# A change to a kernel

A Trainium2 kernel in raw Bass. Each change is traced through the code before it is run; then its result is given, and at the end why.

## The kernel

This version passes the check below. Parts that the changes do not touch are left out, as marked.

~~~python
from contextlib import ExitStack
import concourse.bass as bass
from concourse import mybir
F32 = mybir.dt.float32
F32R = mybir.dt.float32r
ALU = mybir.AluOpType
ACT = mybir.ActivationFunctionType
AX = mybir.AxisListType
P = 128
H, DH = 8, 16
MAIN, PROD8, ONE, LIN = 128, 128, 136, 137
FEAT, DUP, HEAD = 153, 153, 160
SIG, DEN = 16, 17
VS = DH + 1
KV = P + H * VS
REST = FEAT - MAIN
LN_EPS, DEN_EPS, NORM_EPS = 1e-5, 1e-5, 1e-12
FRONT, MIDDLE, FFN, TAIL = range(4)
RING = (
    ("stateT", MIDDLE, 0), ("restT", MIDDLE, 1), ("xT", FRONT, 2), ("acc0", MIDDLE, 0), ("acc1", MIDDLE, 1),
    ("kv0", FRONT, 3), ("kv1", FRONT, 2), ("kv2", FRONT, 3), ("kv3", FRONT, 2), ("qT", FRONT, 0), ("out", MIDDLE, 1),
    ("sq0", FRONT, 2), ("sq1", FRONT, 1), ("rest0", FRONT, 3), ("sq2", FRONT, 0), ("sq3", FRONT, 2), ("sq4", FRONT, 1),
    ("rest1", FRONT, 3), ("sq5", FRONT, 0), ("sq6", FRONT, 2), ("state", FRONT, 1), ("sq7", FRONT, 3))
FPS = (
    ("a0", FFN, 0), ("b0", FFN, 1), ("a1", FFN, 2), ("b1", FFN, 3), ("a2", FFN, 0), ("b2", FFN, 1), ("a3", FFN, 2),
    ("b3", FFN, 3), ("yT", TAIL, 0), ("two0", FFN, 1), ("two1", FFN, 2), ("two2", FFN, 3), ("two3", FFN, 0),
    ("three0", FFN, 1), ("three1", FFN, 3), ("three2", FFN, 2), ("x1T", MIDDLE, 0), ("three3", FFN, 1), ("y", FFN, 3))
def is_positive(count):
    return not isinstance(count, int) or count > 0
def bank_of(table, what):
    return next(b for w, _, b in table if w == what)
def writes_before(table, batches, t, what, bank=None):
    if not isinstance(t, int):
        full = max(stage for _, stage, _ in table)
        per_step = sum(bank in (None, b) for _, _, b in table)
        return per_step * (t - full) + writes_before(table, batches, full, what, bank)
    at = [w for w, _, _ in table].index(what)
    return sum(bank in (None, b) and (step < t or n < at) and 0 <= step - stage < batches
               for step in range(t + 1) for n, (_, stage, b) in enumerate(table))
def build(nc, x, w_q, w_kv, w_out, w1t, w2t, h1t, h2t, w3t, scales, consts, sel_d, out):
    B, N, D = x.shape
    HID = w1t.shape[1]
    NT = N // P
    KT = HID // P
    assert D == P and H * DH == P and NT == 4 and KT == 4 and B % 2 == 0
    x_d = x.rearrange("b (p j) d -> b p j d", j=NT)
    out_d = out.rearrange("b (p j) d -> b p j d", j=NT)
    with ExitStack() as ctx:
        def sb(name, shape, dt=F32):
            return ctx.enter_context(nc.sbuf_tensor(name, shape, dt))
        def sem(name):
            return ctx.enter_context(nc.semaphore(name))
        ring = ctx.enter_context(nc.psum_tensor("ring", [P, 4, 512], F32))
        fps = ctx.enter_context(nc.psum_tensor("fps", [P, 4, 512], F32))
# ... lines 55 to 74 left out
        WN = oh2 + KT * HID
        LOADS = (2, 1, 1, 1)
        w_parts = ((0, o3), (o3, oh1), (oh1, oh2), (oh2, WN))
        middle_of_rest = oh1 + 3 * N + 5 * N // 2
        CHECKS = ((0, o3, 0), (o3, oh1, 1), (oh1, oh1 + 3 * N, 2), (oh1 + 3 * N, middle_of_rest, 3),
                  (middle_of_rest, WN, 3))
        w_hi = sb("w_hi", [P, WN], F32R)
        w_raw = sb("w_raw", [P, WN])
        x_b = [sb(f"x_b{p}", [P, NT, D]) for p in range(2)]
        sq = sb("sq", [P, NT, D])
        ss = sb("ss", [P, NT])
        ssc = sb("ssc", [P, NT])
        rn = sb("rn", [P, NT])
        xn = sb("xn", [P, NT, D])
        xnT_hi = sb("xnT_hi", [P, N], F32R)
        xnT_lo = sb("xnT_lo", [P, N], F32R)
        v_one = sb("v_one", [P, NT, H, 2 * DH])
# ... lines 92 to 94 left out
        qT = [sb(f"qT{g}", [P, N], F32R) for g in range(2)]
# ... lines 96 to 116 left out
        z, o_b = (gate_zo[:, n * N:(n + 1) * N].rearrange("p (j d) -> p j d", j=NT) for n in (2, 3))
# ... lines 118 to 127 left out
        sel_ready = sem("sel_ready")
        qkv_w_loaded, w_out_loaded = sem("qkv_w_loaded"), sem("w_out_loaded")
        ffn_w_loaded = [sem(f"ffn_w_loaded{n}") for n in range(4)]
        x_loaded = [sem(f"x_loaded{p}") for p in range(2)]
        stored = sem("stored")
        consts_set = sem("consts_set")
        qkv_w_ready = sem("qkv_w_ready")
# ... lines 135 to 137 left out
        sq_ready, ss_ready, ssc_ready, rn_ready, xn_ready = (
            sem(n) for n in ("sq_ready", "ss_ready", "ssc_ready", "rn_ready", "xn_ready"))
        x_hi_ready, q_hi_ready, q_lo_ready = sem("x_hi_ready"), sem("q_hi_ready"), sem("q_lo_ready")
        ring_full = sem("ring_full")
        ring_free = [sem(f"ring_free{b}") for b in range(4)]
# ... lines 143 to 157 left out
        def peeled(step, t):
            step(t, t % 2, *(0 <= t - stage < B for stage in range(4)))
        def steps_from_2(eng, step):
            peeled(step, 2)
            with eng.Fori(0, B // 2 - 2) as r:
                for half in range(2):
                    step(2 * r + 3 + half, (1 + half) % 2, True, True, True, True)
            for t in range(B - 1, B + 3):
                peeled(step, t)
        def written(table, t, what):
            return writes_before(table, B, t, what) + 1
        def read(table, t, what):
            return writes_before(table, B, t, what, bank_of(table, what)) + 1
        def is_step(t, n):
            return isinstance(t, int) and t == n
# ... lines 173 to 178 left out
        def low_bits(a, b):
            return w_raw[:, a:b].bitcast(mybir.dt.uint16).rearrange("p (n two) -> p n two", two=2)[:, :, 0]
# ... lines 181 to 186 left out
            return eng.tensor_tensor(out, fixed, moved, ALU.mult)
        @block.sync
        def _(sp):
            sp.dma_start(x_b[0][:, :, :], x_d[0]).then_inc(x_loaded[0], 16)
            sp.dma_start(w_qkv_raw[:, 0:2 * P], w_kv).then_inc(qkv_w_loaded, 16)
            sp.dma_start(w_qkv_raw[:, 2 * P:], w_q).then_inc(qkv_w_loaded, 16)
            def load_ffn_weights(part, *weights):
                for o, w in weights:
                    k, n = w.shape[0] // P, w.shape[1]
                    sp.dma_start(w_raw[:, o:o + k * n].rearrange("p (k n) -> p k n", k=k),
                                 w.rearrange("(k p) n -> p k n", p=P)).then_inc(ffn_w_loaded[part], 16)
            def step(t, par, front, middle, ffn, tail):
                if front and not is_step(t, B - 1):
                    if middle:
                        sp.wait_ge(ring_free[bank_of(RING, "out")], read(RING, t, "out"))
                    sp.dma_start(x_b[1 - par][:, :, :],
                                 x_d[bass.ds(t + 1, 1)].rearrange("b p j d -> (b p) j d")
                                 ).then_inc(x_loaded[1 - par], 16)
                if tail:
                    sp.wait_ge(out_ready, t - 2)
                    sp.dma_start(out_d[bass.ds(t - 3, 1)].rearrange("b p j d -> (b p) j d"), o_b[:, :, :])\
                        .then_inc(stored, 16)
            load_ffn_weights(0, (o1, w1t), (o2, w2t))
            load_ffn_weights(1, (o3, w3t))
            sp.dma_start(sel_raw[:, :], sel_d).then_inc(sel_loaded, 16)
            peeled(step, 0)
            load_ffn_weights(2, (oh1, h1t))
            load_ffn_weights(3, (oh2, h2t))
            sp.dma_start(w_o[:, :], w_out).then_inc(w_out_loaded, 16)
            peeled(step, 1)
            steps_from_2(sp, step)
            sp.wait_ge(stored, 16 * B)
        @block.tensor
        def _(pe):
            def bank_wait(table, free, t, what):
                before = read(table, t, what) - 1
                if is_positive(before):
                    pe.wait_ge(free[bank_of(table, what)], before)
            def transpose_x(t):
                pe.wait_ge(xn_ready, t + 1)
                bank_wait(RING, ring_free, t, "xT")
                for j in range(NT):
                    mm = nc.tensor.transpose(ring[:, bank_of(RING, "xT"), j * P:(j + 1) * P], xn[:, j, :], ident)
                mm.then_inc(ring_full, 1)
                if is_step(t, 0):
                    keep_busy(256)
                    keep_busy(256)
            def project_kv(t, j):
                if j == 0:
                    pe.wait_ge(ring_free[bank_of(RING, "xT")], read(RING, t, "xT"))
                    if is_step(t, 0):
                        pe.wait_ge(qkv_w_ready, 7)
                bank_wait(RING, ring_free, t, f"kv{j}")
                for n, (x_part, w_part) in enumerate(((xnT_hi, w_qkv_hi), (xnT_hi, w_qkv_lo), (xnT_lo, w_qkv_hi))):
                    mm = nc.tensor.matmul(ring[:, bank_of(RING, f"kv{j}"), 0:KV], x_part[:, j * P:(j + 1) * P],
                                          w_part[:, 0:KV], start=(n == 0), stop=(n == 2))
                mm.then_inc(ring_full, 1)
            def project_q(t):
                bank_wait(RING, ring_free, t, "qT")
                for n, (x_part, w_part) in enumerate(((xnT_hi, w_qkv_hi), (xnT_hi, w_qkv_lo), (xnT_lo, w_qkv_hi))):
                    mm = nc.tensor.matmul(ring[:, bank_of(RING, "qT"), :], w_part[:, KV:], x_part[:, :],
                                          start=(n == 0), stop=(n == 2))
                mm.then_inc(ring_full, 1)
            def wait_q_lo(t, g):
                if g == 0:
# ... lines 252 to 282 left out
            def transpose_state(t):
                pe.wait_ge(ring_free[bank_of(RING, "state")], read(RING, t - 1, "state"))
                bank_wait(RING, ring_free, t, "stateT")
                for g in range(2):
                    mm = nc.tensor.transpose(ring[:, bank_of(RING, "stateT"), g * P:(g + 1) * P],
                                             st[:, g, 0:MAIN], ident)
                mm.then_inc(ring_full, 1)
            def transpose_rest(t):
                pe.wait_ge(st_rest_ready, t)
                bank_wait(RING, ring_free, t, "restT")
                nc.tensor.transpose(ring[:, bank_of(RING, "restT"), 0:P],
                                    st_rest[:, :, :, :].rearrange("p g j f -> p (g j f)"), ident).then_inc(ring_full, 1)
# ... lines 295 to 335 left out
            def layer1(t, m, in_full):
                for what, o in ((f"a{m}", o1), (f"b{m}", o2)):
                    bank_wait(FPS, f_free, t, what)
                    if what == "a0":
                        pe.wait_ge(f_free[bank_of(FPS, "x1T")], read(FPS, t - 1, "x1T"))
                    product(bank_of(FPS, what), o + m * P, x1T[0][:, :], x1T[1][:, :], True, True, in_full)\
                        .then_inc(f_full, 1)
# ... lines 343 to 357 left out
            def layer2(t, m, tiles, in_full):
                hidden(t, f"two{m}", oh1, HID, 0, None, m, tiles, in_full)
            def layer3(t, m, tiles, in_full):
                hidden(t, f"three{m}", oh2, HID, 1, "two", m, tiles, in_full)
# ... lines 362 to 370 left out
            def steps_with(in_full):
                def step(t, par, front, middle, ffn, tail):
# ... lines 373 to 393 left out
                    if middle:
                        transpose_state(t)
                        transpose_rest(t)
                    if front:
                        transpose_x(t)
                    if ffn:
                        layer1(t, 2, in_full)
                        layer1(t, 3, in_full)
# ... lines 402 to 471 left out
            def keep_busy(columns):
                ones = v_one[:, :, :, :].rearrange("p j h e -> p (j h e)")
                nc.tensor.matmul(fps[:, 0, 0:columns], ones[:, 0:P], ones[:, 0:columns], start=True, stop=True)
# ... lines 475 to 503 left out
                steps_from_2(pe, steps_with(False))
        @block.scalar
        def _(act):
            def square(t, par):
                act.wait_ge(x_loaded[par], 8 * (t + 2 - par))
                if is_positive(t):
                    act.wait_ge(ss_ready, t)
                nc.scalar.activation(sq[:, :, :], x_b[par][:, :, :], ACT.Square).then_inc(sq_ready, 1)
            def ring_copy(t, what, out, in_, scale=1.0, last=True):
                act.wait_ge(ring_full, written(RING, t, what))
                op = nc.scalar.activation(out, in_, ACT.Copy, scale=scale)
                if last:
                    op.then_inc(ring_free[bank_of(RING, what)], 1)
            def x_hi(t):
                act.wait_ge(ring_full, written(RING, t, "xT"))
                nc.scalar.activation(xnT_hi[:, :], ring[:, bank_of(RING, "xT"), :], ACT.Copy).then_inc(x_hi_ready, 1)
            def copy_kv(t, j):
                bank = ring[:, bank_of(RING, f"kv{j}"), :]
                k = bank[:, 0:P].rearrange("p (h e) -> p h e", e=DH)
                v = bank[:, P:KV].rearrange("p (h e) -> p h e", e=VS)
                ring_copy(t, f"kv{j}", phi_k[:, j, :, LIN:LIN + DH], k, last=False)
                ring_copy(t, f"kv{j}", phi_k[:, j, :, DUP:HEAD], k[:, :, 0:HEAD - DUP], last=False)
                ring_copy(t, f"kv{j}", v_one[:, j, :, 0:VS], v)
            def copy_q(t):
                act.wait_ge(ring_full, written(RING, t, "qT"))
                bank = ring[:, bank_of(RING, "qT"), :]
                nc.scalar.activation(qT[0][0:64, :], bank[0:64, :], ACT.Copy).then_inc(q_hi_ready, 1)
                nc.scalar.activation(qT[1][64:P, :], bank[64:P, :], ACT.Copy).then_inc(q_hi_ready, 1)
            def square_sums(t, *tiles):
                for f in tiles:
                    act.wait_ge(ring_full, written(RING, t, f"sq{f}"))
                    bank = bank_of(RING, f"sq{f}")
                    nc.scalar.activation(phiT[:, f, :], ring[:, bank, :], ACT.Square).then_inc(ring_free[bank], 1)
            def square_rest(t, g):
                bank = bank_of(RING, f"rest{g}")
                act.wait_ge(ring_full, written(RING, t, f"rest{g}"))
                nc.scalar.activation(restq[g][:, :], ring[:, bank, :], ACT.Square, bias=shift_c)\
                    .then_inc(ring_free[bank], 1)
# ... lines 542 to 544 left out
            def weights_low_bits(n):
                a, b, part = CHECKS[n]
                for loaded in range(1, part + 1):
                    act.wait_ge(ffn_w_loaded[loaded], 16 * LOADS[loaded])
                if n > 1:
                    act.wait_ge(lo_sums_ready, n - 1)
                unused = hid[1][1][:, :, :].rearrange("p k n -> p (k n)")
                nc.scalar.activation(unused[:, 0:b - a], low_bits(a, b), ACT.Copy, accum_out=lo_sums[:, n:n + 1])\
                    .then_inc(lo_sums_ready, 1)
# ... lines 554 to 556 left out
            def load_table(function, source=half_c):
                nc.scalar.activation(table_use[:, :], source, function)
            def silu(t, m):
                act.wait_ge(f_full, written(FPS, t, f"a{m}"))
                if m >= 2:
                    act.wait_ge(f_free[bank_of(FPS, f"b{m - 2}")], read(FPS, t, f"b{m - 2}"))
                nc.scalar.activation(gate[:, m % 2, :], fps[:, bank_of(FPS, f"a{m}"), :], ACT.Silu,
                                     scale=s1_c[:, m:m + 1]).then_inc(f_free[bank_of(FPS, f"a{m}")], 1)
# ... lines 565 to 567 left out
            def gelu(t, layer, m):
                what = f"{('two', 'three')[layer]}{m}"
                act.wait_ge(f_full, written(FPS, t, what))
                scale = (hs1_c, hs2_c)[layer][:, m:m + 1]
                bank = bank_of(FPS, what)
                nc.scalar.activation(hid[1 - layer][0][:, m, :], fps[:, bank, :], ACT.Gelu, scale=scale)\
                    .then_inc(gelu_hi_ready, 1)
                nc.scalar.activation(fps[:, bank, :], fps[:, bank, :], ACT.Gelu, scale=scale)\
                    .then_inc(gelu_ready, 1)
            def copy_y(t):
                act.wait_ge(f_full, written(FPS, t, "y"))
                nc.scalar.activation(yT[:, :], fps[:, bank_of(FPS, "y"), :], ACT.Copy, scale=s3_c)\
                    .then_inc(f_free[bank_of(FPS, "y")], 1)
            def step(t, par, front, middle, ffn, tail):
                if is_step(t, 2):
                    square_sums(1, 2)
                    silu(t, 0)
                    square_sums(1, 3)
                    silu(t, 1)
                    square(2, 0)
                    square_sums(1, 4)
                    square_rest(1, 1)
                    square_sums(1, 5, 6)
# ... lines 591 to 600 left out
                if middle:
                    ring_copy(t, "stateT", w_main[:, :], ring[:, bank_of(RING, "stateT"), 0:2 * P], half_c)
                    ring_copy(t, "restT", w_rest[:, :], ring[:, bank_of(RING, "restT"), 0:P])
                if front:
                    x_hi(t)
                if is_step(t, 0):
                    act.wait_ge(sel_loaded, 16)
                    nc.scalar.activation(sel[:, :], sel_raw[:, :], ACT.Copy).then_inc(sel_ready, 1)
                if is_step(t, 1):
                    weights_low_bits(3)
# ... lines 611 to 626 left out
                    copy_q(t)
                if front:
                    copy_kv(t, 3)
                if ffn:
                    gelu(t, 0, 0)
                    gelu(t, 0, 1)
                if front and not is_step(t, 0):
                    copy_q(t)
                if ffn:
                    gelu(t, 0, 2)
                    gelu(t, 0, 3)
                if is_step(t, 1):
                    load_table(ACT.Silu)
                if front:
                    square_sums(t, 0, 1)
                if ffn:
# ... lines 643 to 648 left out
                    square_sums(t, 2)
                if ffn:
                    gelu(t, 1, 1)
                if front and not is_step(t, 1) and not is_step(t, B - 1):
                    square(t + 1, 1 - par)
                if front and not is_step(t, 1):
                    square_sums(t, 3)
                if ffn:
# ... lines 657 to 670 left out
                if middle and not is_step(t, 1):
                    load_table(ACT.Silu)
            act.dma_start(col[:, :], scales).then_inc(scales_loaded, 16)
            act.dma_start(const[:, :], consts).then_inc(consts_loaded, 16)
            act.wait_ge(consts_set, 1)
            load_table(ACT.Square, v_one[:, 0, 0, 0:1])
            square(0, 0)
            weights_low_bits(1)
            act.wait_ge(consts_loaded, 16)
            peeled(step, 0)
            peeled(step, 1)
            act.wait_ge(scales_loaded, 16)
            steps_from_2(act, step)
        @block.vector
        def _(dve):
            def sum_squares(t):
                dve.wait_ge(sq_ready, t + 1)
                nc.vector.tensor_reduce(ss[:, :], sq[:, :, :], AX.X, ALU.add).then_inc(ss_ready, 1)
                dve.wait_ge(ss_ready, t + 1)
                if is_positive(t):
                    dve.wait_ge(rn_ready, t)
                nc.vector.tensor_scalar(ssc[:, :], ss[:, :], NORM_EPS ** 2, 1.0 / D, ALU.max, ALU.mult)\
                    .then_inc(ssc_ready, 1)
            def phi_k_main(t, j):
                dve.wait_ge(ring_free[bank_of(RING, f"kv{j}")], read(RING, t, f"kv{j}"))
                products(nc.vector, j).then_inc(phi_k_ready, 1)
            def x_lo(t):
                bank = bank_of(RING, "xT")
                dve.wait_ge(x_hi_ready, t + 1)
                nc.vector.tensor_tensor(xnT_lo[:, :], ring[:, bank, :], xnT_hi[:, :].bitcast(F32), ALU.subtract)\
                    .then_inc(ring_free[bank], 1)
            def q_lo(t, *groups):
                bank = bank_of(RING, "qT")
                if 0 in groups:
                    dve.wait_ge(q_hi_ready, 2 * t + 1)
                    nc.vector.tensor_tensor(qT[0][64:P, :], ring[0:64, bank, :], qT[0][0:64, :].bitcast(F32),
                                            ALU.subtract).then_inc(q_lo_ready, 1)
                if 1 in groups:
                    dve.wait_ge(q_hi_ready, 2 * t + 2)
                    nc.vector.tensor_tensor(qT[1][0:64, :], ring[64:P, bank, :], qT[1][64:P, :].bitcast(F32),
                                            ALU.subtract).then_inc(ring_free[bank], 1)
            def normalise(t):
                for g in range(2):
                    bank = bank_of(RING, f"acc{g}")
                    dve.wait_ge(ring_full, written(RING, t, f"acc{g}"))
                    nc.vector.transpose(num_tok[:, g * N:(g + 1) * N], ring[:, bank, :]).then_inc(ring_free[bank], 1)
                num = num_tok.rearrange("p (g b e) -> p g b e", g=2, e=32)
# ... lines 718 to 728 left out
            def norm_scale(n, sm, mv2, rs, s_mv, s_rs, dst, ready):
                dve.wait_ge(s_mv, n + 1)
                dve.wait_ge(s_rs, n + 1)
                for j in range(NT):
                    op = nc.vector.tensor_scalar(dst[:, j, :], sm[:, j, :], mv2[:, j, 0:1], rs[:, j:j + 1],
                                                 ALU.subtract, ALU.mult)
                op.then_inc(ready, 1)
            def sum_x1(t, par):
                bank = bank_of(RING, "out")
                dve.wait_ge(ring_full, written(RING, t, "out"))
                nc.vector.tensor_tensor(x1p[:, :, :].rearrange("p j d -> p (j d)"),
                                        x_b[par][:, :, :].rearrange("p j d -> p (j d)"), ring[:, bank, :],
                                        ALU.add).then_inc(ring_free[bank], 1)
                dve.wait_ge(ring_free[bank], read(RING, t, "out"))
                for j in range(NT):
                    nc.vector.bn_stats(stats[:, j, :], x1p[:, j, :])
                dve.drain()
                for j in range(NT):
                    op = nc.vector.bn_aggr(mv[:, j, :], stats[:, j, :])
                op.then_inc(mv_ready, 1)
                dve.wait_ge(mv_ready, t)
                nc.vector.tensor_scalar(veps[:, :], mv[:, :, 1], LN_EPS, None, ALU.add).then_inc(veps_ready, 1)
            def sum_z(t, par):
                bank = bank_of(FPS, "yT")
                if is_positive(t - 3):
                    dve.wait_ge(out_ready, t - 3)
                dve.wait_ge(f_full, written(FPS, t, "yT"))
                nc.vector.tensor_tensor(z[:, :, :].rearrange("p j d -> p (j d)"),
                                        x1[par][:, :, :].rearrange("p j d -> p (j d)"), fps[:, bank, :],
# ... lines 758 to 767 left out
            def x1_lo(t):
                bank = bank_of(FPS, "x1T")
                dve.wait_ge(x1hi_ready, t)
                nc.vector.tensor_tensor(x1T[1][:, :], fps[:, bank, :], x1T[0][:, :].bitcast(F32),
                                        ALU.subtract).then_inc(f_free[bank], 1)
            def gate_mult(t, m):
                a, b = f"a{m}", f"b{m}"
                dve.wait_ge(f_full, written(FPS, t, b))
                dve.wait_ge(f_free[bank_of(FPS, a)], read(FPS, t, a))
                nc.vector.scalar_tensor_tensor(out=h32[:, m, :], in0=fps[:, bank_of(FPS, b), :],
                                               scalar=s2_c[:, m:m + 1], in1=gate[:, m % 2, :], op0=ALU.mult,
                                               op1=ALU.mult).then_inc(f_free[bank_of(FPS, b)], 1)
            def gate_lo(t, m):
                dve.wait_ge(hi_ready, KT * (t - 2) + m + 1)
                nc.vector.tensor_tensor(hid[0][1][:, m, :], h32[:, m, :], hid[0][0][:, m, :].bitcast(F32),
                                        ALU.subtract).then_inc(split_ready, 1)
            def gelu_tile(t, layer, m):
                bank = bank_of(FPS, f"{('two', 'three')[layer]}{m}")
                hi, lo = hid[1 - layer][0][:, m, :], hid[1 - layer][1][:, m, :]
                dve.wait_ge(gelu_ready, 2 * KT * (t - 2) + KT * layer + m + 1)
                nc.vector.tensor_tensor(lo, fps[:, bank, :], hi.bitcast(F32), ALU.subtract)\
                    .then_inc(f_free[bank], 1)
            def step(t, par, front, middle, ffn, tail):
                if ffn:
                    gate_mult(t, 0)
                    gate_mult(t, 1)
                if is_step(t, 2):
                    sum_squares(2)
                if front:
                    x_lo(t)
                if ffn:
                    gate_lo(t, 0)
                    gate_mult(t, 2)
# ... lines 801 to 805 left out
                    normalise(t)
                if tail:
                    sum_z(t, 1 - par)
                if ffn:
                    gelu_tile(t, 0, 0)
                if front:
                    phi_k_main(t, 0)
                if ffn:
                    gelu_tile(t, 0, 1)
                if front:
                    q_lo(t, 0, 1)
                if ffn:
                    gelu_tile(t, 0, 2)
                if middle:
                    sum_x1(t, 1 - par)
                if ffn:
                    gelu_tile(t, 0, 3)
                if front:
                    phi_k_main(t, 1)
                if ffn:
                    gelu_tile(t, 1, 0)
                if middle:
# ... lines 828 to 835 left out
                    gelu_tile(t, 1, 2)
                if middle:
                    x1_lo(t)
                if front and not is_step(t, B - 1):
                    sum_squares(t + 1)
                if ffn:
                    gelu_tile(t, 1, 3)
                if tail:
# ... lines 844 to 846 left out
            def square_sums(t, f):
                bank = bank_of(RING, f"sq{f}")
                dve.wait_ge(ring_full, written(RING, t, f"sq{f}"))
                nc.vector.tensor_copy(phiT[:, f, :], ring[:, bank, :]).then_inc(sum_copied, 1)
                dve.wait_ge(sum_copied, 1)
                nc.vector.tensor_tensor(phiT[:, f, :], phiT[:, f, :], ring[:, bank, :], ALU.mult)\
                    .then_inc(ring_free[bank], 1)
            def first_step():
                x_lo(0)
# ... lines 856 to 865 left out
            def second_step():
# ... lines 867 to 873 left out
                nc.vector.tensor_reduce(lo_sum[:, :], fps[0:1, 3, 0:len(CHECKS)], AX.X, ALU.add)\
                    .then_inc(lo_sum_ready, 1)
                phi_k_main(1, 0)
                sum_x1(1, 0)
                q_lo(1, 0)
                norm_scale(0, x1p, mv, rstd, mv_ready, rstd_ready, x1[0], x1_ready)
                q_lo(1, 1)
                x1_lo(1)
                phi_k_main(1, 1)
                phi_k_main(1, 2)
                phi_k_main(1, 3)
# ... lines 885 to 887 left out
            w_v = w_qkv[:, P:KV].rearrange("p (h e) -> p h e", e=VS)
            nc.vector.tensor_scalar(w_qkv[:, 0:P], w_qkv_raw[:, 0:P], gam_c, None, ALU.mult).then_inc(qkv_w_ready, 1)
            nc.vector.tensor_scalar(w_v[:, :, 0:DH], w_qkv_raw[:, P:2 * P].rearrange("p (h e) -> p h e", e=DH), gam_c,
                                    None, ALU.mult).then_inc(qkv_w_ready, 1)
            nc.vector.tensor_scalar(w_qkv[:, KV:], w_qkv_raw[:, 2 * P:], gam_c, DH ** -0.5, ALU.mult, ALU.mult)\
                .then_inc(qkv_w_ready, 1)
# ... lines 894 to 896 left out
            dve.wait_ge(qkv_w_ready, 4)
            nc.vector.tensor_scalar(w_v[:, :, SIG], w_sum[:, :], 0.5, None, ALU.mult).then_inc(qkv_w_ready, 1)
            dve.wait_ge(qkv_w_ready, 5)
            nc.vector.tensor_copy(w_qkv_hi[:, :], w_qkv[:, :]).then_inc(qkv_w_ready, 1)
# ... lines 901 to 905 left out
            steps_from_2(dve, step)
        @block.gpsimd
        def _(pool):
            def normed_x(t, par):
                pool.wait_ge(ssc_ready, t + 1)
                nc.gpsimd.tensor_tensor(rn[:, :], ssc[:, :], neg_half, ALU.pow).then_inc(rn_ready, 1)
                pool.wait_ge(rn_ready, t + 1)
                if is_positive(t):
                    pool.wait_ge(ring_full, written(RING, t - 1, "xT"))
                nc.gpsimd.tensor_tensor(xn[:, :, :], x_b[par][:, :, :],
                                        rn[:, :].unsqueeze(2).to_broadcast([P, NT, D]), ALU.mult)\
                    .then_inc(xn_ready, 1)
            def k_small(t, pair):
                j0 = 2 * pair
                for j in (j0, j0 + 1):
                    pool.wait_ge(ring_free[bank_of(RING, f"kv{j}")], read(RING, t, f"kv{j}"))
                if is_positive(2 * t + pair):
                    pool.wait_ge(k_small_ready, 2 * t + pair)
                k = phi_k[:, j0:j0 + 2, :, LIN:LIN + DH]
                half_sum, ones = (v_one[:, j0:j0 + 2, :, n] for n in (SIG, DEN))
                nc.gpsimd.tensor_tensor(k_half[:, :, :], half_sum, neg_half[:, 0:2].unsqueeze(2).to_broadcast([P, 2, H]),
                                        ALU.subtract).then_inc(k_half_ready, 1)
                nc.gpsimd.tensor_tensor(phi_k[:, j0:j0 + 2, :, ONE], ones, half_sum, ALU.subtract)
                pool.wait_ge(k_half_ready, 2 * t + pair + 1)
                nc.gpsimd.tensor_tensor(k_mid[:, :, :, :], k, k_half[:, :, :].unsqueeze(3).to_broadcast([P, 2, H, DH]),
                                        ALU.subtract).then_inc(k_mid_ready, 1)
                nc.gpsimd.tensor_tensor(phi_k[:, j0:j0 + 2, :, PROD8:PROD8 + 8], k[:, :, :, 0:8], k[:, :, :, 8:16],
                                        ALU.mult)
                pool.wait_ge(k_mid_ready, 2 * t + pair + 1)
                nc.gpsimd.tensor_tensor(phi_k[:, j0:j0 + 2, :, 0:DH], k, k_mid[:, :, :, :], ALU.mult)\
                    .then_inc(k_small_ready, 1)
            def spread_rest(t):
                pool.wait_ge(ring_free[bank_of(RING, "state")], read(RING, t - 1, "state"))
                nc.gpsimd.tensor_tensor(st_rest[:, :, :, 0:REST],
                                        st[:, :, MAIN:FEAT].unsqueeze(2).to_broadcast([P, 2, 2, REST]),
                                        mask_rest.unsqueeze(1).to_broadcast([P, 2, 2, REST]), ALU.mult)\
                    .then_inc(st_rest_ready, 1)
            def inv_std(n, var_ready, var, rs, rs_ready):
                pool.wait_ge(var_ready, n + 1)
                nc.gpsimd.tensor_tensor(rs[:, :], var[:, :], neg_half[:, :], ALU.pow).then_inc(rs_ready, 1)
            def step(t, par, front, middle, ffn, tail):
                if middle:
                    spread_rest(t)
                if front:
                    k_small(t, 0)
                if tail:
                    inv_std(t - 3, zveps_ready, zveps, zrstd, zrstd_ready)
                if front:
                    k_small(t, 1)
                if middle:
                    inv_std(t - 1, veps_ready, veps, rstd, rstd_ready)
                if front and not is_step(t, B - 1):
                    normed_x(t + 1, 1 - par)
            nc.gpsimd.memset(v_one[:, :, :, :], 1.0)
            nc.gpsimd.memset(st_rest[:, :, :, :], 0.0).then_inc(consts_set, 1)
            pool.wait_ge(consts_loaded, 16)
            normed_x(0, 0)
            peeled(step, 0)
            spread_rest(1)
            k_small(1, 0)
            inv_std(0, veps_ready, veps, rstd, rstd_ready)
            pool.wait_ge(x1_ready, 1)
            k_small(1, 1)
            normed_x(2, 0)
            steps_from_2(pool, step)
def kernel(**inputs):
    import numpy as _np
    import concourse.bacc as _bacc
    from concourse import mybir as _mybir
    from concourse.bass_utils import run_bass_kernel_spmd as _run
    a = {k: _np.ascontiguousarray(v) for k, v in inputs.items()}
    data = {
        "x": a["L0_attn_x"], "w_q": a["L0_attn_w_q"], "w_kv": a["L0_attn_w_kv"], "w_out": a["L0_attn_w_out"],
    }
    by_half = data["w_q"].reshape(128, 2, 2, 2, DH).transpose(0, 2, 1, 3, 4)
    data["w_q"] = _np.ascontiguousarray(by_half.reshape(128, 128))
    data["w_out"] = _np.ascontiguousarray(data["w_out"].reshape(2, 4, DH, 128).transpose(1, 0, 2, 3).reshape(128, 128))
    for name in ("w1", "w2", "h1", "h2", "w3"):
        data[name] = _np.ascontiguousarray(a[f"L0_ffn_{name}_w"].T)
# ... lines 985 to 1002 left out
    arrays, args = {}, []
    for name, arr in data.items():
        arrays[f"in_{name}"] = arr
        args.append(nc.dram_tensor(f"in_{name}", arr.shape, _mybir.dt.from_np(arr.dtype), kind="ExternalInput").ap())
    args.append(nc.dram_tensor("out_0", data["x"].shape, _mybir.dt.float32, kind="ExternalOutput").ap())
    build(nc, *args)
    r = _run(nc, [arrays], core_ids=[0])
    return r.results[0]["out_0"]
~~~

## The check

Each version is built for the chip and then run in the instruction-level simulator with its race detector on. The run must end, and the outputs must be finite and agree with the reference within bounds. A version can fail by a data race, a semaphore race, a deadlock, NaN or inf, wrong values, a read of memory that it has not written, or a refusal by the build. The simulator fills memory that was never written with NaN and refuses most reads of bytes that still belong to an earlier tile. The race detector takes semaphore waits and drains, with what follows from them, as order. Queue order serves between TensorE's matmuls and transposes, except in the row-tile case below; on another engine it does not order a compute instruction's write after an earlier compute instruction's read, whatever the distance. It also counts as data races, when nothing orders them, two engines on one PSUM bank and 32-partition quadrant, reads included; two matmuls from different row tiles of one tiling mode into one bank and quadrant; and two Pool instructions in which different Q7 cores both read or both write the same 16 partitions, the cores being counted from each operand's start partition. A wait on an engine's compute instruction covers its earlier compute instructions. Most reads of SBUF or PSUM bytes last written under another tensor's name are refused, padding included.

## Change 1, to the kernel above

~~~diff
--- before.py
+++ after.py
@@ -25,6 +25,7 @@
     ("a0", FFN, 0), ("b0", FFN, 1), ("a1", FFN, 2), ("b1", FFN, 3), ("a2", FFN, 0), ("b2", FFN, 1), ("a3", FFN, 2),
     ("b3", FFN, 3), ("yT", TAIL, 0), ("two0", FFN, 1), ("two1", FFN, 2), ("two2", FFN, 3), ("two3", FFN, 0),
     ("three0", FFN, 1), ("three1", FFN, 3), ("three2", FFN, 2), ("x1T", MIDDLE, 0), ("three3", FFN, 1), ("y", FFN, 3))
+FIRST_ONLY = {"xT": 2}
 def is_positive(count):
     return not isinstance(count, int) or count > 0
 def bank_of(table, what):
@@ -32,19 +33,22 @@
 def writes_before(table, batches, t, what, bank=None):
     if not isinstance(t, int):
         full = max(stage for _, stage, _ in table)
-        per_step = sum(bank in (None, b) for _, _, b in table)
+        per_step = sum(bank in (None, b) and w not in FIRST_ONLY for w, _, b in table)
         return per_step * (t - full) + writes_before(table, batches, full, what, bank)
     at = [w for w, _, _ in table].index(what)
-    return sum(bank in (None, b) and (step < t or n < at) and 0 <= step - stage < batches
-               for step in range(t + 1) for n, (_, stage, b) in enumerate(table))
-def build(nc, x, w_q, w_kv, w_out, w1t, w2t, h1t, h2t, w3t, scales, consts, sel_d, out):
+    return sum(bank in (None, b) and (step < t or n < at) and 0 <= step - stage < FIRST_ONLY.get(w, batches)
+               for step in range(t + 1) for n, (w, stage, b) in enumerate(table))
+def build(nc, x, xT, w_q, w_kv, w_out, w1t, w2t, h1t, h2t, w3t, scales, consts, sel_d, rn_rows, out):
     B, N, D = x.shape
     HID = w1t.shape[1]
     NT = N // P
     KT = HID // P
     assert D == P and H * DH == P and NT == 4 and KT == 4 and B % 2 == 0
     x_d = x.rearrange("b (p j) d -> b p j d", j=NT)
-    out_d = out.rearrange("b (p j) d -> b p j d", j=NT)
+    x_res_d = x.rearrange("b (j p) d -> b p j d", j=NT)
+    out_d = out.rearrange("b (j p) d -> b p j d", j=NT)
+    rn_d = rn_rows.rearrange("(p j) -> p j", j=NT)
+    rn_all = bass.AP(rn_rows.tensor, rn_rows.offset, [[0, P], [1, N]])
     with ExitStack() as ctx:
         def sb(name, shape, dt=F32):
             return ctx.enter_context(nc.sbuf_tensor(name, shape, dt))
@@ -80,11 +84,15 @@
                   (middle_of_rest, WN, 3))
         w_hi = sb("w_hi", [P, WN], F32R)
         w_raw = sb("w_raw", [P, WN])
-        x_b = [sb(f"x_b{p}", [P, NT, D]) for p in range(2)]
+        x_nrm = sb("x_nrm", [P, NT, D])
+        x_res = sb("x_res", [P, NT, D])
         sq = sb("sq", [P, NT, D])
         ss = sb("ss", [P, NT])
         ssc = sb("ssc", [P, NT])
         rn = sb("rn", [P, NT])
+        rn_row = sb("rn_row", [P, N])
+        x_cols = sb("x_cols", [P, N])
+        x_scaled = sb("x_scaled", [P, N])
         xn = sb("xn", [P, NT, D])
         xnT_hi = sb("xnT_hi", [P, N], F32R)
         xnT_lo = sb("xnT_lo", [P, N], F32R)
@@ -128,7 +136,9 @@
         sel_ready = sem("sel_ready")
         qkv_w_loaded, w_out_loaded = sem("qkv_w_loaded"), sem("w_out_loaded")
         ffn_w_loaded = [sem(f"ffn_w_loaded{n}") for n in range(4)]
-        x_loaded = [sem(f"x_loaded{p}") for p in range(2)]
+        nrm_loaded, x1_nrm_loaded, res_loaded = sem("nrm_loaded"), sem("x1_nrm_loaded"), sem("res_loaded")
+        cols_loaded, rn_stored, rn_row_loaded = sem("cols_loaded"), sem("rn_stored"), sem("rn_row_loaded")
+        x_scaled_ready, x_lo_ready = sem("x_scaled_ready"), sem("x_lo_ready")
         stored = sem("stored")
         consts_set = sem("consts_set")
         qkv_w_ready = sem("qkv_w_ready")
@@ -187,7 +197,7 @@
             return eng.tensor_tensor(out, fixed, moved, ALU.mult)
         @block.sync
         def _(sp):
-            sp.dma_start(x_b[0][:, :, :], x_d[0]).then_inc(x_loaded[0], 16)
+            sp.dma_start(x_nrm[:, :, :], x_d[0]).then_inc(nrm_loaded, 16)
             sp.dma_start(w_qkv_raw[:, 0:2 * P], w_kv).then_inc(qkv_w_loaded, 16)
             sp.dma_start(w_qkv_raw[:, 2 * P:], w_q).then_inc(qkv_w_loaded, 16)
             def load_ffn_weights(part, *weights):
@@ -195,13 +205,35 @@
                     k, n = w.shape[0] // P, w.shape[1]
                     sp.dma_start(w_raw[:, o:o + k * n].rearrange("p (k n) -> p k n", k=k),
                                  w.rearrange("(k p) n -> p k n", p=P)).then_inc(ffn_w_loaded[part], 16)
+            def load_norm_parts(n):
+                sp.wait_ge(sq_ready, n)
+                sp.dma_start(x_nrm[:, :, :], x_d[bass.ds(n, 1)].rearrange("b p j d -> (b p) j d"))\
+                    .then_inc(nrm_loaded, 16)
+            def load_cols(n):
+                if is_positive(n - 2):
+                    sp.wait_ge(x_scaled_ready, n - 2)
+                sp.dma_start(x_cols[:, :], xT[bass.ds(n, 1)].rearrange("b d n -> (b d) n")).then_inc(cols_loaded, 16)
+            def spread_norms(n):
+                sp.wait_ge(rn_ready, n + 1)
+                sp.dma_start(rn_d, rn[:, :]).then_inc(rn_stored, 16)
+                sp.wait_ge(rn_stored, 16 * (n - 1))
+                sp.dma_start(rn_row[:, :], rn_all).then_inc(rn_row_loaded, 16)
+            def load_residual(n):
+                if is_positive(n):
+                    sp.wait_ge(ring_free[bank_of(RING, "out")], read(RING, n, "out"))
+                sp.dma_start(x_res[:, :, :], x_res_d[bass.ds(n, 1)].rearrange("b p j d -> (b p) j d"))\
+                    .then_inc(res_loaded, 16)
             def step(t, par, front, middle, ffn, tail):
                 if front and not is_step(t, B - 1):
-                    if middle:
-                        sp.wait_ge(ring_free[bank_of(RING, "out")], read(RING, t, "out"))
-                    sp.dma_start(x_b[1 - par][:, :, :],
-                                 x_d[bass.ds(t + 1, 1)].rearrange("b p j d -> (b p) j d")
-                                 ).then_inc(x_loaded[1 - par], 16)
+                    if not is_step(t, 1):
+                        load_norm_parts(t + 1)
+                    load_cols(t + 1)
+                    if not is_step(t, 1):
+                        spread_norms(t + 1)
+                if front:
+                    load_residual(t)
+                if is_step(t, 1):
+                    spread_norms(2)
                 if tail:
                     sp.wait_ge(out_ready, t - 2)
                     sp.dma_start(out_d[bass.ds(t - 3, 1)].rearrange("b p j d -> (b p) j d"), o_b[:, :, :])\
@@ -209,10 +241,13 @@
             load_ffn_weights(0, (o1, w1t), (o2, w2t))
             load_ffn_weights(1, (o3, w3t))
             sp.dma_start(sel_raw[:, :], sel_d).then_inc(sel_loaded, 16)
-            peeled(step, 0)
+            sp.dma_start(o_b[:, :, :], x_d[1]).then_inc(x1_nrm_loaded, 16)
             load_ffn_weights(2, (oh1, h1t))
             load_ffn_weights(3, (oh2, h2t))
+            load_residual(0)
             sp.dma_start(w_o[:, :], w_out).then_inc(w_out_loaded, 16)
+            sp.wait_ge(xn_ready, 1)
+            sp.dma_start(x_nrm[:, :, :], x_d[2]).then_inc(nrm_loaded, 16)
             peeled(step, 1)
             steps_from_2(sp, step)
             sp.wait_ge(stored, 16 * B)
@@ -232,7 +267,9 @@
                     keep_busy(256)
                     keep_busy(256)
             def project_kv(t, j):
-                if j == 0:
+                if j == 0 and not is_step(t, 0) and not is_step(t, 1):
+                    pe.wait_ge(x_lo_ready, t - 1)
+                elif j == 0:
                     pe.wait_ge(ring_free[bank_of(RING, "xT")], read(RING, t, "xT"))
                     if is_step(t, 0):
                         pe.wait_ge(qkv_w_ready, 7)
@@ -394,8 +431,8 @@
                     if middle:
                         transpose_state(t)
                         transpose_rest(t)
-                    if front:
-                        transpose_x(t)
+                    if is_step(t, 0):
+                        transpose_x(0)
                     if ffn:
                         layer1(t, 2, in_full)
                         layer1(t, 3, in_full)
@@ -504,11 +541,17 @@
                 steps_from_2(pe, steps_with(False))
         @block.scalar
         def _(act):
-            def square(t, par):
-                act.wait_ge(x_loaded[par], 8 * (t + 2 - par))
+            def square(t):
+                if is_step(t, 1):
+                    act.wait_ge(x1_nrm_loaded, 16)
+                elif is_step(t, 0):
+                    act.wait_ge(nrm_loaded, 16)
+                else:
+                    act.wait_ge(nrm_loaded, 16 * t)
                 if is_positive(t):
                     act.wait_ge(ss_ready, t)
-                nc.scalar.activation(sq[:, :, :], x_b[par][:, :, :], ACT.Square).then_inc(sq_ready, 1)
+                nc.scalar.activation(sq[:, :, :], o_b if is_step(t, 1) else x_nrm[:, :, :], ACT.Square)\
+                    .then_inc(sq_ready, 1)
             def ring_copy(t, what, out, in_, scale=1.0, last=True):
                 act.wait_ge(ring_full, written(RING, t, what))
                 op = nc.scalar.activation(out, in_, ACT.Copy, scale=scale)
@@ -516,7 +559,9 @@
                     op.then_inc(ring_free[bank_of(RING, what)], 1)
             def x_hi(t):
                 act.wait_ge(ring_full, written(RING, t, "xT"))
-                nc.scalar.activation(xnT_hi[:, :], ring[:, bank_of(RING, "xT"), :], ACT.Copy).then_inc(x_hi_ready, 1)
+                nc.scalar.activation(xnT_hi[:, :].rearrange("c (p j) -> c j p", j=NT),
+                                     ring[:, bank_of(RING, "xT"), :].rearrange("c (j p) -> c j p", j=NT), ACT.Copy)\
+                    .then_inc(x_hi_ready, 1)
             def copy_kv(t, j):
                 bank = ring[:, bank_of(RING, f"kv{j}"), :]
                 k = bank[:, 0:P].rearrange("p (h e) -> p h e", e=DH)
@@ -584,7 +629,6 @@
                     silu(t, 0)
                     square_sums(1, 3)
                     silu(t, 1)
-                    square(2, 0)
                     square_sums(1, 4)
                     square_rest(1, 1)
                     square_sums(1, 5, 6)
@@ -601,7 +645,7 @@
                 if middle:
                     ring_copy(t, "stateT", w_main[:, :], ring[:, bank_of(RING, "stateT"), 0:2 * P], half_c)
                     ring_copy(t, "restT", w_rest[:, :], ring[:, bank_of(RING, "restT"), 0:P])
-                if front:
+                if is_step(t, 0) or is_step(t, 1):
                     x_hi(t)
                 if is_step(t, 0):
                     act.wait_ge(sel_loaded, 16)
@@ -627,6 +671,8 @@
                     copy_q(t)
                 if front:
                     copy_kv(t, 3)
+                if ffn and front and not is_step(t, B - 1):
+                    square(t + 1)
                 if ffn:
                     gelu(t, 0, 0)
                     gelu(t, 0, 1)
@@ -636,6 +682,7 @@
                     gelu(t, 0, 2)
                     gelu(t, 0, 3)
                 if is_step(t, 1):
+                    square(2)
                     load_table(ACT.Silu)
                 if front:
                     square_sums(t, 0, 1)
@@ -649,8 +696,8 @@
                     square_sums(t, 2)
                 if ffn:
                     gelu(t, 1, 1)
-                if front and not is_step(t, 1) and not is_step(t, B - 1):
-                    square(t + 1, 1 - par)
+                if is_step(t, 0):
+                    square(1)
                 if front and not is_step(t, 1):
                     square_sums(t, 3)
                 if ffn:
@@ -674,7 +721,7 @@
             act.dma_start(const[:, :], consts).then_inc(consts_loaded, 16)
             act.wait_ge(consts_set, 1)
             load_table(ACT.Square, v_one[:, 0, 0, 0:1])
-            square(0, 0)
+            square(0)
             weights_low_bits(1)
             act.wait_ge(consts_loaded, 16)
             peeled(step, 0)
@@ -697,7 +744,9 @@
             def x_lo(t):
                 bank = bank_of(RING, "xT")
                 dve.wait_ge(x_hi_ready, t + 1)
-                nc.vector.tensor_tensor(xnT_lo[:, :], ring[:, bank, :], xnT_hi[:, :].bitcast(F32), ALU.subtract)\
+                by_tile = xnT_hi[:, :].bitcast(F32).rearrange("c (p j) -> c j p", j=NT)
+                nc.vector.tensor_tensor(xnT_lo[:, :].rearrange("c (p j) -> c j p", j=NT),
+                                        ring[:, bank, :].rearrange("c (j p) -> c j p", j=NT), by_tile, ALU.subtract)\
                     .then_inc(ring_free[bank], 1)
             def q_lo(t, *groups):
                 bank = bank_of(RING, "qT")
@@ -733,11 +782,12 @@
                     op = nc.vector.tensor_scalar(dst[:, j, :], sm[:, j, :], mv2[:, j, 0:1], rs[:, j:j + 1],
                                                  ALU.subtract, ALU.mult)
                 op.then_inc(ready, 1)
-            def sum_x1(t, par):
+            def sum_x1(t):
                 bank = bank_of(RING, "out")
+                dve.wait_ge(res_loaded, 16 * t)
                 dve.wait_ge(ring_full, written(RING, t, "out"))
                 nc.vector.tensor_tensor(x1p[:, :, :].rearrange("p j d -> p (j d)"),
-                                        x_b[par][:, :, :].rearrange("p j d -> p (j d)"), ring[:, bank, :],
+                                        x_res[:, :, :].rearrange("p j d -> p (j d)"), ring[:, bank, :],
                                         ALU.add).then_inc(ring_free[bank], 1)
                 dve.wait_ge(ring_free[bank], read(RING, t, "out"))
                 for j in range(NT):
@@ -791,10 +841,6 @@
                 if ffn:
                     gate_mult(t, 0)
                     gate_mult(t, 1)
-                if is_step(t, 2):
-                    sum_squares(2)
-                if front:
-                    x_lo(t)
                 if ffn:
                     gate_lo(t, 0)
                     gate_mult(t, 2)
@@ -806,21 +852,21 @@
                     normalise(t)
                 if tail:
                     sum_z(t, 1 - par)
+                if front and not is_step(t, B - 1):
+                    sum_squares(t + 1)
                 if ffn:
                     gelu_tile(t, 0, 0)
-                if front:
-                    phi_k_main(t, 0)
-                if ffn:
                     gelu_tile(t, 0, 1)
                 if front:
                     q_lo(t, 0, 1)
                 if ffn:
                     gelu_tile(t, 0, 2)
                 if middle:
-                    sum_x1(t, 1 - par)
+                    sum_x1(t)
                 if ffn:
                     gelu_tile(t, 0, 3)
                 if front:
+                    phi_k_main(t, 0)
                     phi_k_main(t, 1)
                 if ffn:
                     gelu_tile(t, 1, 0)
@@ -836,8 +882,6 @@
                     gelu_tile(t, 1, 2)
                 if middle:
                     x1_lo(t)
-                if front and not is_step(t, B - 1):
-                    sum_squares(t + 1)
                 if ffn:
                     gelu_tile(t, 1, 3)
                 if tail:
@@ -874,10 +918,11 @@
                 nc.vector.tensor_reduce(lo_sum[:, :], fps[0:1, 3, 0:len(CHECKS)], AX.X, ALU.add)\
                     .then_inc(lo_sum_ready, 1)
                 phi_k_main(1, 0)
-                sum_x1(1, 0)
+                sum_x1(1)
                 q_lo(1, 0)
                 norm_scale(0, x1p, mv, rstd, mv_ready, rstd_ready, x1[0], x1_ready)
                 q_lo(1, 1)
+                sum_squares(2)
                 x1_lo(1)
                 phi_k_main(1, 1)
                 phi_k_main(1, 2)
@@ -906,15 +951,28 @@
             steps_from_2(dve, step)
         @block.gpsimd
         def _(pool):
-            def normed_x(t, par):
+            def norm_of_x(t):
                 pool.wait_ge(ssc_ready, t + 1)
+                if is_positive(t - 2):
+                    pool.wait_ge(rn_stored, 16 * (t - 2))
                 nc.gpsimd.tensor_tensor(rn[:, :], ssc[:, :], neg_half, ALU.pow).then_inc(rn_ready, 1)
+            def normed_x(t, x_part):
+                norm_of_x(t)
                 pool.wait_ge(rn_ready, t + 1)
                 if is_positive(t):
                     pool.wait_ge(ring_full, written(RING, t - 1, "xT"))
-                nc.gpsimd.tensor_tensor(xn[:, :, :], x_b[par][:, :, :],
-                                        rn[:, :].unsqueeze(2).to_broadcast([P, NT, D]), ALU.mult)\
+                nc.gpsimd.tensor_tensor(xn[:, :, :], x_part, rn[:, :].unsqueeze(2).to_broadcast([P, NT, D]), ALU.mult)\
                     .then_inc(xn_ready, 1)
+            def normed_cols(t):
+                pool.wait_ge(cols_loaded, 16 * (t - 1))
+                pool.wait_ge(rn_row_loaded, 16 * (t - 1))
+                pool.wait_ge(ring_full, written(RING, t - 1, "qT"))
+                nc.gpsimd.tensor_tensor(xnT_hi[:, :], x_cols[:, :], rn_row[:, :], ALU.mult).then_inc(x_hi_ready, 1)
+                nc.gpsimd.tensor_tensor(x_scaled[:, :], x_cols[:, :], rn_row[:, :], ALU.mult).then_inc(x_scaled_ready, 1)
+                pool.wait_ge(x_scaled_ready, t - 1)
+                pool.wait_ge(x_hi_ready, t + 1)
+                nc.gpsimd.tensor_tensor(xnT_lo[:, :], x_scaled[:, :], xnT_hi[:, :].bitcast(F32), ALU.subtract)\
+                    .then_inc(x_lo_ready, 1)
             def k_small(t, pair):
                 j0 = 2 * pair
                 for j in (j0, j0 + 1):
@@ -947,26 +1005,29 @@
                 if middle:
                     spread_rest(t)
                 if front:
+                    normed_cols(t)
                     k_small(t, 0)
                 if tail:
                     inv_std(t - 3, zveps_ready, zveps, zrstd, zrstd_ready)
+                if front and not is_step(t, B - 1):
+                    norm_of_x(t + 1)
                 if front:
                     k_small(t, 1)
                 if middle:
                     inv_std(t - 1, veps_ready, veps, rstd, rstd_ready)
-                if front and not is_step(t, B - 1):
-                    normed_x(t + 1, 1 - par)
             nc.gpsimd.memset(v_one[:, :, :, :], 1.0)
             nc.gpsimd.memset(st_rest[:, :, :, :], 0.0).then_inc(consts_set, 1)
             pool.wait_ge(consts_loaded, 16)
-            normed_x(0, 0)
-            peeled(step, 0)
+            normed_x(0, x_nrm[:, :, :])
+            k_small(0, 0)
+            k_small(0, 1)
+            normed_x(1, o_b)
             spread_rest(1)
             k_small(1, 0)
             inv_std(0, veps_ready, veps, rstd, rstd_ready)
             pool.wait_ge(x1_ready, 1)
             k_small(1, 1)
-            normed_x(2, 0)
+            norm_of_x(2)
             steps_from_2(pool, step)
 def kernel(**inputs):
     import numpy as _np
@@ -975,8 +1036,9 @@
     from concourse.bass_utils import run_bass_kernel_spmd as _run
     a = {k: _np.ascontiguousarray(v) for k, v in inputs.items()}
     data = {
-        "x": a["L0_attn_x"], "w_q": a["L0_attn_w_q"], "w_kv": a["L0_attn_w_kv"], "w_out": a["L0_attn_w_out"],
+        "x": a["L0_attn_x"], "xT": None, "w_q": a["L0_attn_w_q"], "w_kv": a["L0_attn_w_kv"], "w_out": a["L0_attn_w_out"],
     }
+    data["xT"] = _np.ascontiguousarray(data["x"].transpose(0, 2, 1))
     by_half = data["w_q"].reshape(128, 2, 2, 2, DH).transpose(0, 2, 1, 3, 4)
     data["w_q"] = _np.ascontiguousarray(by_half.reshape(128, 128))
     data["w_out"] = _np.ascontiguousarray(data["w_out"].reshape(2, 4, DH, 128).transpose(1, 0, 2, 3).reshape(128, 128))
@@ -1004,6 +1066,7 @@
     for name, arr in data.items():
         arrays[f"in_{name}"] = arr
         args.append(nc.dram_tensor(f"in_{name}", arr.shape, _mybir.dt.from_np(arr.dtype), kind="ExternalInput").ap())
+    args.append(nc.dram_tensor("rn_rows", [512], _mybir.dt.float32).ap())
     args.append(nc.dram_tensor("out_0", data["x"].shape, _mybir.dt.float32, kind="ExternalOutput").ap())
     build(nc, *args)
     r = _run(nc, [arrays], core_ids=[0])
~~~

### Trace

1. The diff, hunk by hunk.
- `FIRST_ONLY = {"xT": 2}` and `writes_before`: item xT (ring bank 2) counts only in steps 0 and 1, and leaves `per_step`.
- `build`: new DRAM inputs `xT` and `rn_rows`; `x_res_d` and `out_d` use token order (j p).
- Buffers: `x_b` becomes `x_nrm` and `x_res`; `rn_row`, `x_cols`, `x_scaled` are added.
- Semaphores: `nrm_loaded`, `x1_nrm_loaded`, `res_loaded`, `cols_loaded`, `rn_stored`, `rn_row_loaded`, `x_scaled_ready`, `x_lo_ready`.
- Sync: new loads, and a round trip of `rn` through DRAM.
- PE: `project_kv` waits on `x_lo_ready` from step 2; `transpose_x` runs in this step body only at step 0.
- Act: `square` moves, `x_hi` runs only in steps 0 and 1 and permutes columns, `o_b` serves as x[1].
- DVE: `x_lo` leaves the step body; `sum_squares` and `phi_k_main(t, 0)` move; `sum_x1` reads `x_res`.
- Pool: `norm_of_x` writes `rn`, and `normed_cols` writes `xnT_hi`, `x_scaled`, `xnT_lo`.
- Host: `xT` is the transposed x, and `rn_rows` is a 512-element DRAM scratch.

2. The norm round trip. `spread_norms(n)` waits `rn_ready >= n+1`, stores `rn`, waits `rn_stored >= 16*(n-1)` and reads it back. For n=2 the target is 16, the first store; for n=3 it is 32. One store is in flight at a time, so 16 more means that it has landed. Can the reload overwrite `rn_row` under a Pool read? Reload n=3 waits `rn_ready` 4, raised by `norm_of_x(3)`, which Pool issues after `normed_cols(2)`; a wait on that instruction covers the earlier ones. `norm_of_x(3)` waits `rn_stored` 16 before replacing `rn`. DRAM reuse is covered too, because `normed_cols(2)` waited `rn_row_loaded` 16.

3. `x_cols`. Loads start at n=2: `cols_loaded` is 16, and `normed_cols(2)` waits 16*(2-1)=16. `load_cols(3)` waits `x_scaled_ready` 1, the second multiply of step 2, which covers the first. That place holds.

4. `xnT_hi` and `xnT_lo`. Pool waits `ring_full >= written(RING, t-1, "qT")` before writing. PE waits `x_lo_ready >= t-1`: 1 at step 2, after one subtraction. `x_scaled` is rewritten in step 3 only after the step-2 qT matmul, itself behind `x_lo_ready` 1. `x_hi_ready` has 2 increments from Act and the third from Pool, matching `t+1`=3. Operands are SBUF only and start at partition 0, so Pool may take them and each Q7 core keeps its own partitions.

5. Raw x. `nrm_loaded` goes 16 for x[0], 32 for x[2], 48 for x[3]; `square(2)` waits 32 and `square(3)` 48. The x[2] load waits `xn_ready` 1, and the x[3] load waits `sq_ready` 3. `o_b` is loaded with x[1] before `square(1)` and `normed_x(1, o_b)` use it, the former behind 16 on `x1_nrm_loaded` and the latter through the chain `sq_ready`, `ss_ready`, `ssc_ready`.
Residual: `load_residual(0)` gives 16 and `sum_x1(1)` waits 16; `load_residual(1)` waits for the bank of out to be read.

6. Could Sync's order hang? In step 2 it waits `rn_ready` 4 before `load_residual(2)`. DVE's `sum_squares(3)` stands before `sum_x1(2)`, which waits `res_loaded` 32. Act's `square(3)` stands after `copy_kv(2, 3)`. That copy needs banks 2 and 3 freed by Act copies. No printed edge leads back, so no cycle shows.

7. Token order. `rn[p, j]` is token 4p+j; `rn_d` writes it at 4p+j, and `rn_row` is in natural order like `x_cols`. `x_hi` and `x_lo` map ring column (j p) to natural (p j). Tile j then holds tokens 128j+p, as `x_res_d` and `out_d` expect. The values agree.

8. Now the counts with xT only in two steps. RING has 22 items: 5 MIDDLE and 17 FRONT. Real writes are 17 in step 0, 22 in step 1, and 21 in each full step from 2, given that PE's unseen second-step lines still produce xT. For integer t the sum is exact: at t=2 stateT is number 17+22+1=40.

9. Is the symbolic branch exact? It returns `per_step * (t - full) + writes_before(table, batches, full, what, bank)` with `full`=1 for RING and `per_step`=21. For qT at T=2 (Pool's t-1 when t=3): 21 + (17+9) = 47 before; the truth is 17+22+8=47. It matches, because the extra xT of step 1 lies before qT in the table and is counted at `full`.

10. For items that stand before xT, namely stateT (index 0) and restT (index 1), the extra xT of step 1 lies after them and is missed. stateT at T=3: 21*2 + 17 = 59 before, so `written` is 60. The truth is 17+22+21=60 before, so stateT is number 61. restT gets 61 where 62 is its own. The deficit is 1 at every symbolic T. The old table gave 22*2+17=61 and 17+22+22=61, so it was exact.

11. Who uses these? Act in the loop body: `ring_copy(t, "stateT", w_main[:, :], ring[:, bank_of(RING, "stateT"), 0:2 * P], half_c)`, whose only printed wait is `act.wait_ge(ring_full, written(RING, t, what))`. With 60 it is met when sq7 of step 2 is written, before PE's `transpose_state(3)` completes. The PE write and the Act read then share ring bank 0 in all quadrants. The restT copy waits 61, met by stateT, and reads bank 1 while restT may still be in flight.

12. Does another line restore the order? PE's transposes precede `layer1(t, 2)` and `layer1(t, 3)`; an Act wait on a2 before this copy would cover them. Act lines 591 to 600 are left out. The printed step-2 block has only silu 0 and 1 in that place. `bank_wait` on PE counts bank 0 for stateT and bank 1 for restT; xT is in bank 2, so those counts are right, but they only order PE after earlier readers. `f_full` for a0 or b1 would not cover the transposes if, as printed for 2 and 3, the later tiles follow them.

13. Does the loop run? `eng.Fori(0, B // 2 - 2)` has trips for B of 6 or more, covering t=3 to B-2. B is not printed, but a four-batch input would make the loop pointless. The Trainium skill's PSUM page states that two engines on one bank and quadrant at once raise a collision, reads included, so this is more than a stale read.

14. Weighing. The DMA round trip, buffer reuse and layout close. The symbolic count for stateT and restT is one short from t=3 onward, leaving Act's reads unordered with PE's writes. Wrong values could follow, but the unordered access is what should be met first. Forecast: a data race on ring bank 0 (then bank 1) at the first loop trip.

Verdict before the run: it fails with a data race (chance of passing: 7 in 100).

### Result

The version failed with a data race.

~~~text
PsumBankConflict: PSUM bank conflict (core 0): Activation READ(ring) and the earlier PE WRITE(ring) both use PSUM bank 0, partitions 0-31, and nothing orders them: the earlier instruction is PE instruction #335 and engine Activation is only synchronized with PE instructions through #331.
Prior Instruction I-2354 :  PE Matmult out=[dt.float32@ring_set+128:[[2048, 128], [1, 128]]] in=[dt.float32@const_set:[[184, 128], [1, 128]], dt.float32@st_set+153:[[306, 128], [1, 128]]] start_tensor_calc=True stop_tensor_calc=True is_transpose=True tile_size=(128, 128) tile_position=(0, 0)  update:S[ring_full]++1
Current Instruction I-3908 : ACT Activation wait:S[ring_full]>=R[Activation_tmp_3905] out=[dt.float32@w_main_set:[[256, 128], [1, 256]]] in=[dt.float32@ring_set:[[2048, 128], [1, 256]], 0, dt.float32@const_set+182:[[184, 128], [1, 1]], 0] func=ActivationFunctionType.Copy  update:S[ring_free0]++1
~~~

## Trying a fix

Step 10 found it: the message's `ring_full` wait is the `stateT` copy, asking for 60 at t=3 where 61 is needed, so Activation is ordered only through PE #331 while #335 writes bank 0. `restT` shares the slip. Extrapolation must start at step 2, after the last `xT`.

~~~diff
--- before.py
+++ after.py
@@ -33,5 +33,5 @@
 def writes_before(table, batches, t, what, bank=None):
     if not isinstance(t, int):
-        full = max(stage for _, stage, _ in table)
+        full = max(stage + FIRST_ONLY.get(w, 0) for w, stage, _ in table)
         per_step = sum(bank in (None, b) and w not in FIRST_ONLY for w, _, b in table)
         return per_step * (t - full) + writes_before(table, batches, full, what, bank)
~~~

For RING `full` becomes 2, so `stateT` at t=3 gives 21 + (17+22) = 60 before it and the wait asks for 61; `restT` asks for 62. The qT count at T=2 stays 47, and FPS keeps `full` 3. Both copies now wait for their own transposes, with no new wait or buffer. The risk is a fault later in the loop or in the last steps that this race hid, such as a reuse of the new buffers. Chance of passing: 85 in 100.

The patched version passed the check.

The pass confirms that counting from step 2 orders both `ring_copy` reads, and that no further fault of the change shows in the check; the patched version was not run on a chip. It cures the fault, gives up nothing of the change and adds no order beyond the copies' own transposes. One word is too strong: "Extrapolation must start at step 2"; any later base up to step B-1 gives the same counts in the loop. The one edit mends `restT` too; no other printed place needs it.

## Why change 1 failed

A closed form that extrapolates by a constant amount per step is exact for items on either side of the irregular one only if every step from the base step to those where the form is used, both included, adds that amount. With a base of 1, every later step of the loop adds 21, but step 1 itself adds 22, and its `xT` comes after `stateT` and `restT`. Before the change every step from 1 to B-1 had 22 writes, so a base of 1 was exact in the loop.

A chip would be exposed too. The Trainium skill's PSUM page says that a TensorE write and a ScalarE read overlapping on one bank and quadrant raise a collision and spoil the read; the short wait allows that, and also a read of stale data.

The trace in hindsight. Steps 10 and 11 decided it: the count one short, and the `ring_copy` whose only printed wait is that count. The arithmetic of steps 8 and 9 holds as well. Step 8 rested on left-out lines ("given that PE's unseen second-step lines still produce xT"), and step 12 left Activation's hidden lines open. The message settles the latter: nothing hidden orders Activation after the transpose. It also settles step 13's doubt about the trip count, since the wait target is a register. The pass bears out what steps 2 to 7 found of the round trip, the buffers and the layout, as far as the check reaches. The shortfall of `restT` never had a message of its own; it rests on the same arithmetic.

To carry over. When an item in a table of counted writes stops recurring, recompute the closed-form count for an item before it and one after it at the first loop trip, and check that the base step lies past the last irregular step.
